# A change to a kernel

A Trainium2 kernel in raw Bass. Each change is traced through the code before it is run; then its result is given, and at the end why.

## The inputs

From the reference program:

~~~python
kernel_name = 'mk_adj_resnorm_d4_adj_64_c667c9'
~~~

The reference program's inputs, by name, type and shape:

~~~text
x: float32 [8, 2048, 64]
adj: float32 [2048, 2048]
L0_gnn_embedding: float32 [2048, 16]
L0_gnn_weight: float32 [16, 3, 64, 64]
L0_gnn_bias: float32 [16, 64]
L1_gnn_a: float32 [128, 1]
L2_gnn_W: float32 [64, 64]
L2_gnn_b: float32 [64]
L3_gnn_intervention_value: float32 [1, 64]
L3_gnn_W1: float32 [64, 128]
L3_gnn_b1: float32 [64]
L3_gnn_W2: float32 [64, 64]
L3_gnn_b2: float32 [64]
~~~

## The kernel

This version passes the check below. Parts that the changes do not touch are left out, as marked.

~~~python
import numpy as np
import concourse.bass as bass
from concourse import mybir
from contextlib import ExitStack
F32 = mybir.dt.float32
F16 = mybir.dt.float16
F8 = mybir.dt.float8e4
I32 = mybir.dt.int32
ALU = mybir.AluOpType
ACT = mybir.ActivationFunctionType
AX = mybir.AxisListType
RED = bass.bass_isa.ReduceOp
NT = 16
B, C, D = 8, 64, 16
BC = B * C
N = 2048
NC = 4
# ... lines 18 to 28 left out
cSG, cISG, cKG = 36, 40, 44
# ... lines 30 to 32 left out
        self.e, self.sem, self.n = e, sem, 0
# ... lines 34 to 44 left out
ENDS = {1: (0, 0), 4: (1, 2), 5: (0, 2), 6: (1, 0)}
PAIR_UNITS = [(i, b + jj) for i, b in ENDS.values() for jj in range(2)]
def ending(n, s, jj):
    i, b = ENDS[s]
    return 2 * (n % 2) + i, b + jj
def place(p, c, j):
    return 16 * (p - 1) + 8 * (c // 2) + PAIR_UNITS.index((c % 2, j))
# ... lines 52 to 60 left out
def middle_order():
    after, rest = {}, {}
# ... lines 63 to 112 left out
    order = []
    for u in range(16):
        c, j = divmod(u, 4)
        beside = []
# ... lines 117 to 131 left out
def last_order(after):
    order = []
    late, half, between = {}, {}, {}
    def at(y, *steps):
        (late if y < 32 else half).setdefault(y if y < 32 else y - 32, []).extend(steps)
    def on(h, *steps):
        half.setdefault(h, []).extend(steps)
# ... lines 139 to 196 left out
    for n, s, jj, h in ((6, 1, 0, 61), (6, 1, 1, 62), (6, 4, 0, 69), (6, 4, 1, 70), (6, 5, 0, 71), (6, 5, 1, 72), (6, 6, 0, 72),
                        (6, 6, 1, 73), (7, 1, 0, 75), (7, 1, 1, 76), (7, 4, 0, 80), (7, 4, 1, 81)):
        on(h, ("F", *ending(n, s, jj)), ("sq", 3, *ending(n, s, jj)))
    def outs(n, s):
        return [("out", *ending(n, s, jj)) for jj in range(2)]
    for n, s, h in ((6, 1, 64), (6, 4, 71), (6, 5, 74), (6, 6, 75), (7, 1, 77)):
        u = ending(n, s, 0)
        on(h, ("var3", *u), ("root3", *u), ("rs3", *u), *outs(n, s))
    r, (u, v), (x, y) = ending(7, 4, 0), [ending(7, 5, jj) for jj in range(2)], [ending(7, 6, jj) for jj in range(2)]
# ... lines 206 to 213 stand in the diff
            order.append(("branch",))
# ... lines 215 to 220 stand in the diff
    return order
def block_of(n, jj, what):
    return 2 * (n % 2) + int(what[1]) - 1, 2 * (int(what[2]) - 1) + jj
def take(n, jj, *whats):
    return [("G", n // 2, *block_of(n, jj, w)) for w in whats]
# ... lines 226 to 230 left out
TAIL = last_order(_rest)
_cut = TAIL.index(("branch",))
BEFORE, AFTER = MIDDLE + TAIL[:_cut], TAIL[_cut + 1:]
def gnn_kernel(nc, x_in, at_in, a_in, embt_in, sm_in, bx_in, w0_in, a12_in, w0bb_in, dr_in, out):
    ctx = ExitStack()
    with ctx:
        def sb(name, shape, dt):
            return ctx.enter_context(nc.sbuf_tensor(name, shape, dt))
        def sem(name):
            return ctx.enter_context(nc.semaphore(name))
# ... lines 241 to 243 left out
        S = sb("S", [128, 2, NC, NT, 128], F16)
        T = sb("T", [128, NC, 2, N], F16)
        X = sb("X", [128, NT, BC], F32)
        R = sb("R", [128, 3, N], F32)
# ... lines 248 to 250 left out
        hat = sb("hat", [128, 2, 6, 128], F16)
# ... lines 252 to 276 left out
        s_small, s_bx, s_w0, s_embed = (sem(f"s_{k}") for k in ("small", "bx", "w0", "embed"))
        s_bm, s_xhi, s_xlo, s_xm, s_cnt, s_xsum, s_xl, s_xc = (
            sem(f"s_{k}") for k in ("bm", "xhi", "xlo", "xm", "cnt", "xsum", "xl", "xc"))
        s_xa = sem("s_xa")
        s_wb, s_wsq, s_wsqr, s_wroot, s_wz, s_whi, s_wlo = (
            sem(f"s_{k}") for k in ("wb", "wsq", "wsqr", "wroot", "wz", "whi", "wlo"))
        s_p1, s_u1h, s_u1, s_nr, s_sign, s_q, s_dg = (
            sem(f"s_{k}") for k in ("p1", "u1h", "u1", "nr", "sign", "q", "dg"))
        s_nbm, s_nb, s_b2b, s_wm, s_wmc, s_abs, s_wn, s_wnc, s_hs, s_hh, s_hl = (
# ... lines 286 to 292 stand in the diff
        s_acc = [sem(f"s_acc{k}") for k in range(2)]
        s_pc, s_fc = sem("s_pc"), sem("s_fc")
        s_sq, s_red, s_var, s_sd, s_rs = (sem(f"s_{k}") for k in ("sq", "red", "var", "sd", "rs"))
        s_n = [sem(f"s_n{k}") for k in range(4)]
        s_sum, s_mean, s_msum, s_neg, s_exp, s_row, s_y1 = (
            sem(f"s_{k}") for k in ("sum", "mean", "msum", "neg", "exp", "row", "y1"))
        s_sh, s_sl = sem("s_sh"), sem("s_sl")
        s_p = sem("s_p")
        s_zh, s_zl, s_w, s_bl, s_y2 = (sem(f"s_{k}") for k in ("zh", "zl", "w", "bl", "y2"))
        s_vt, s_vrow, s_vh, s_vl, s_b2 = (sem(f"s_{k}") for k in ("vt", "vrow", "vh", "vl", "b2"))
        s_d, s_dh, s_dl = (sem(f"s_{k}") for k in ("d", "dh", "dl"))
        s_g, s_ut, s_uh, s_ul = (sem(f"s_{k}") for k in ("g", "ut", "uh", "ul"))
        s_gt, s_gh, s_gl = (sem(f"s_{k}") for k in ("gt", "gh", "gl"))
        s_f, s_y3 = sem("s_f"), sem("s_y3")
# ... lines 307 to 310 left out
        s_cp, s_ad = sem("s_cp"), sem("s_ad")
# ... lines 312 to 315 left out
        def bank(b):
            return PS[:, b * 512:(b + 1) * 512]
        def col(k):
            return cs[:, k:k + 1]
        def grid(ap, n=C):
            return ap.rearrange("p (b c) -> p b c", c=n)
# ... lines 322 to 326 left out
        def chunk(c):
            return slice(128 * c, 128 * c + 128)
        def block(j):
            return slice(512 * j, 512 * j + 512)
        def xpart(c, j):
            return X[:, 4 * j:4 * j + 4, chunk(c)]
        def four(ap):
            return ap.rearrange("p (t d) -> p t d", d=128)
# ... lines 335 to 352 left out
        RT = [flatR[:, 512 * k:512 * k + 512] for k in range(4)]
# ... lines 354 to 362 left out
        ST = T3[:, 2560:2944].rearrange("p (a k n) -> p a k n", a=4, k=3)
        XS = BD[:, :, :].rearrange("p k n -> p (k n)")
        CR = [flatR[:, k:k + C] for k in (5248, 5312, 5536)]
        rk = flatR[:, 5504:5520]
# ... lines 367 to 384 left out
        def half_of(n, what, h, jj):
            if what in ("S1", "S2"):
                return SUM[int(what[1]) - 1][:, h, 4 * jj:4 * jj + 4, :]
            if what == "S3":
                return SUM3[jj][:, h, :, :]
            return spart(h, *block_of(n, jj, "X21" if what == "S4" else what))
        def mask(what, jj):
            i = int(what[1])
            if what[0] == "T":
                return BT[:, i - 1, :, block(jj)]
            return Bm[:, 8 * (i - 1):8 * i, block(2 * (int(what[2]) - 1) + jj)]
        def slot_done(n, s, jj):
            return 16 + 14 * (n - 2) + 2 * s + jj + 1
# ... lines 398 to 406 left out
        CPN = {x: n for n, x in enumerate(y for y in TAIL if y[0] == "t22" or y[0] == "V" and y[2] in (0, 2))}
        ADN = {x: n for n, x in enumerate(y for y in TAIL if y[0] == "V" and y[2] in (1, 3, 4, 5))}
        def cut_before(n, jj, what):
            uses = [(m, i) for m in range(2, n + 1) for i in range(2)
                    if (m, i) < (n, jj) and apart(m, i, what) == apart(n, jj, what)]
            return CN["cut", *uses[-1], what] + 1 if uses else None
        RTW = {}
# ... lines 414 to 419 stand in the diff
                    RTW[x] = held.get(buf)
                    if s in ENDS:
                        held[buf] = place(x[1] // 2, *ending(x[1], s, jj)) + 1
        def rt_buf(s, jj):
            return (2 if s in (2, 5) else 0) + jj
        take_rt()
        def pair_bank(n, s, jj):
            return (2 if s in (1, 3, 5) else 4 if n % 2 == 0 else 0) + jj
        pair_free = {}
        aux_bank, aux_free, z_first = {}, {}, {}
        def z_bank(n):
# ... lines 431 to 436 stand in the diff
            turn = 0
            for step in HEAD + MIDDLE:
                kind, n = step[0], step[1] if len(step) > 1 else 0
                if kind == "mean":
                    b = turn
                    aux_bank[step] = b
                    aux_free[step] = held[b]
                    held[b] = (s_msum, n + 1)
# ... lines 445 to 455 left out
        def take_banks():
            held = {2: (s_u1, 11), 3: (s_wmc, 1), 4: (s_nb, 1), 5: (s_nb, 2), 6: (s_wnc, 1), 7: (s_wnc, 2)}
            for steps, banks in ((HEAD, (3, 4, 5, 6, 7)), (MIDDLE, ()), (TAIL, (3, 4, 5, 6, 7))):
                if steps is TAIL:
                    for b in range(3, 8):
                        held[b] = (s_za, 3 * (last_round(b) + 1))
                if steps is MIDDLE:
                    for b in range(2, 8):
                        z_first[b] = held[b]
                n = 0
                for step in steps:
# ... lines 467 to 472 stand in the diff
                            banks = (6, 7, *((0, 1) if m % 2 == 0 else (4, 5)))
                            for k in range(13, 16) if m == 2 else ():
                                held[product_bank(k)] = (s_zl, k + 1)
                        elif s == 4 and q == 2:
                            banks = (6, 7)
                        if q % 2 == 0:
                            x = pair_bank(m, s, q // 2)
                            pair_free[step] = held[x]
                            held[x] = after_slot(m, s, q // 2)
                        continue
                    if kind == "mean" and steps is MIDDLE:
                        continue
                    elif kind == "mean":
# ... lines 486 to 493 stand in the diff
                        done = (s_tot, 2)
                    elif kind == "t22":
                        done = (s_cp, CPN[step] + 1)
                    else:
                        continue
                    b = banks[n % len(banks)]
                    n += 1
                    aux_bank[step] = b
                    aux_free[step] = held[b]
                    held[b] = done
        def order3(c, j):
            return place(3, c, j) - 32
# ... lines 506 to 515 left out
            if k < 3:
                return (unit_free["P", 0], product_first[1], (s_za, 3 * (last_round(2) + 1)))[k]
            return s_zl, k - 2
        SQN, SQPREV, SQBUF, REDN, VARN, RSN = {}, {}, {}, {}, {}, {}
        def norm_key(x):
            return (3, *x[1:3]) if x[0][-1] == "3" else x[1:]
# ... lines 522 to 527 stand in the diff
                    elif x[1] < 2 or x[1] == 2 and x[2] < 2:
                        buf = 4 + len(SQN) % 4
                    else:
                        buf = (6 if x[1] == 2 else 8) + len(SQN) % 2
                    SQBUF[x[1:]] = buf
                    SQPREV[x[1:]] = held.get(buf)
                    SQN[x[1:]] = len(SQN)
                    held[buf] = x[1:]
                elif x[0] == "red":
                    REDN[x[1:]] = len(REDN)
                elif x[0] in ("var", "root3"):
                    VARN[norm_key(x)] = len(VARN)
                elif x[0] in ("rs", "rs3"):
                    RSN[norm_key(x)] = len(RSN)
        number_norms()
        ORDER3 = [ending(n, s, jj) for n in (6, 7) for s in ENDS for jj in range(2)]
# ... lines 544 to 550 stand in the diff
            return (SQ + SQC)[SQBUF[L, c, j]]
        def st_part(L, c, j, k, m=1):
            if L == 3:
                return ST[:, 2 + order3(c, j) // 2 % 2, k, 8 * (j % 2):8 * (j % 2) + 8 * m]
            return ST[:, (c % 2) + (2 if L == 1 else 0), k, :]
        def sync_head(e):
            def tiles_of_x(k):
                t = XGROUPS[k]
                e.dma_start(X[:, t, :], xr[:, t, :]).then_inc(s_x[k], 16)
# ... lines 560 to 575 left out
            def turned_ax(u):
# ... lines 577 to 580 left out
                for h in range(2):
                    e.dma_start_transpose(spart(h, c, j), T[:, c, h, block(j)]).then_inc(s_t1[j], 16)
# ... lines 583 to 600 left out
            for m in range(6, NT):
                if m == 10:
                    e.dma_start(row_r, dr_in).then_inc(s_dr, 16)
# ... lines 604 to 610 left out
                turned_ax(u)
            e.wait_ge(s_zp, 8 * NT)
            for it in range(NT):
                if it:
                    e.wait_ge(s_sign, it)
# ... lines 616 to 622 stand in the diff
            e.wait_ge(*aux_free[step])
            return bank(aux_bank[step])
        def by_diagonal(e, o, c, j):
            for k in range(4):
                t = 4 * j + k
# ... lines 628 to 635 stand in the diff
                e.matmul(ok, th, hat[:, 0, kind, :], start=True, stop=False)
# ... lines 637 to 646 stand in the diff
                    m = e.matmul(o, stile(h, t, c), Bm[:, t, block(j)], start=(t == 0 and h == 0),
                                 stop=(last and t == NT - 1 and h == 1))
            return m
        def product1(e, v, q):
            c, j = UNITS[v]
# ... lines 652 to 717 left out
        def tensor_steps(e, steps):
            for step in steps:
# ... lines 720 to 724 left out
                elif kind == "Z":
# ... lines 726 to 740 left out
                    for i in range(9):
                        kd, part = divmod(i, 3)
# ... lines 743 to 756 left out
                elif kind == "P":
# ... lines 758 to 771 left out
                    m.then_inc(s_p, 1)
                elif kind == "M":
# ... lines 774 to 777 left out
                    if q % 2 == 0:
                        e.wait_ge(*pair_free[step])
# ... lines 780 to 784 left out
                    for t in range(4):
                        for h in range(2):
                            m = e.matmul(o, half_of(n, what, h, q % 2)[:, t, :], b[:, 4 * (q % 2) + t, :],
                                         start=(s in (0, 1, 3) and q % 2 == 0 and t == 0 and h == 0),
                                         stop=(not last and q % 2 == 1 and t == 3 and h == 1), skip_group_check=s not in (0, 1, 3))
                    if q % 2 == 1:
# ... lines 791 to 796 stand in the diff
                elif kind == "total":
                    o = pe_aux(e, step)
                    e.wait_ge(s_cw, 1)
                    e.matmul(o[:, 0:2], ones[:, :], sums[:, 0, :], start=True, stop=True).then_inc(s_tot, 1)
                elif kind == "W":
                    c, j = step[1:]
                    o = pe_aux(e, step)
                    e.wait_ge(s_zl, 4 * c + j + 1)
                    e.wait_ge(s_hl, 1)
                    by_weight(e, o, c, j, 5).then_inc(s_w, 1)
# ... lines 807 to 811 left out
                elif kind == "G":
                    p, c, j = step[1:]
                    o = pe_aux(e, step)
# ... lines 815 to 817 left out
                    else:
                        e.wait_ge(s_gl, place(p - 1, c, j) + 1)
                    by_weight(e, o, c, j, 2 + min(p - 1, 1)).then_inc(s_g, 1)
                elif kind == "F":
                    c, j = step[1:]
# ... lines 823 to 828 stand in the diff
            for jt in range(NT):
                e.wait_ge(s_x[[jt in range(g.start, g.stop) for g in XGROUPS].index(True)], 16)
                fn(S[:, 0, :, jt, :], four(X[:, jt, :]), ACT.Copy, scale=SX).then_inc(s_xhi, 1)
                if jt:
                    e.wait_ge(s_xm, jt)
                fn(T3[:, 1536:2048], X[:, jt, :], ACT.Square, accum_out=xm[:, jt:jt + 1]).then_inc(s_xm, 1)
                if jt == 8:
                    e.wait_ge(s_wb, 2)
                    fn(WZ[:, 1, :, :].rearrange("p k n -> p (k n)"), w0, ACT.Square, accum_out=wst[:, 0:1]).then_inc(s_wsq, 1)
                elif jt == 10:
                    e.wait_ge(s_wsqr, 1)
                    fn(col(cT3), col(cT3), ACT.Sqrt).then_inc(s_wroot, 1)
                elif jt == 11:
                    e.wait_ge(s_wz, 1)
                    fn(WZ[:, 0, :, :].rearrange("p k n -> p (k n)"), w0, ACT.Copy, scale=col(cZ)).then_inc(s_whi, 1)
            for step in HEAD:
# ... lines 845 to 847 left out
                elif kind == "dg":
                    e.wait_ge(s_q, 1)
                    for t in range(NT):
                        fn(dg[:, t, :], i16[:, :], ACT.Copy, scale=q64[:, t:t + 1]).then_inc(s_dg, 1)
                elif kind == "wn":
                    e.wait_ge(s_hs, 1)
                    fn(hat[:, 0, 4, :], BX[:, 0, :], ACT.Copy, scale=col(cW2))
                    fn(hat[:, 0, 5, :], BX[:, 1, :], ACT.Copy, scale=col(cWL)).then_inc(s_hh, 1)
                elif kind == "F2":
                    act_e2(e, step[1])
        def act_e1(e, n):
            c, j = divmod(n, 2) if n < 8 else UNITS[n - 8]
            b = n if n < 8 else unit_bank["P1", n - 8]
            e.wait_ge(s_f1, n + 1)
# ... lines 862 to 865 left out
            e.activation(T[:, c, 0, block(j)], bank(b), ACT.Copy).then_inc(s_u1h, 1)
        def act_e2(e, u):
            e.wait_ge(s_f2, u + 1)
# ... lines 869 to 872 left out
            e.activation(U2[:, u % 3, 0, :], bank(unit_bank["P2", u]), ACT.Copy).then_inc(s_u2h, 1)
        def scalar_steps(e, steps):
            def fn(o, i, f, **kw):
                return e.activation(o, i, f, **kw)
            for step in steps:
# ... lines 878 to 882 left out
                elif kind == "scales" and step[1] == 1:
                    e.wait_ge(s_xc, NT)
                    e.wait_ge(s_hs, 2)
                    for t in range(2):
                        fn(hat[:, 0, t:4:2, :], BD[:, t::2, :], ACT.Copy,
                           scale=cs[:, cRho64 + t:cRho64 + t + 1]).then_inc(s_hh, 1)
                elif kind == "Z":
# ... lines 890 to 896 left out
                    ps = zpair(2 * n4 + g)
                    for d in range(DV, 8):
                        fn(grid(AT[:, 3 * g + d - DV, :]), ps[:, :, d, :], ACT.Copy,
                           scale=emb[:, it, 8 * g + d:8 * g + d + 1]).then_inc(s_za, 1)
                elif kind == "sq":
                    L, c, j = step[1:]
# ... lines 903 to 905 left out
                    else:
                        e.wait_ge((None, s_y1, s_y2, s_y3)[L], (order3(c, j) if L == 3 else u) + 1)
                    if L == 3 and summed_by_act(c, j):
                        r = order3(c, j) // 2
                        if r >= 2:
                            e.wait_ge(s_rs, RSN[first_of(*ORDER3[2 * r - 4])] + 1)
                            e.wait_ge(s_sq, SQN[L, c, j])
                        o, q = four(sq_buf(L, c, j)), st_part(L, c, j, 0)
                        for i in range(8):
                            t, d = i // 2, slice(64 * (i % 2), 64 * (i % 2) + 64)
                            m = fn(o[:, t, d], X[:, 4 * j + t, 128 * c + d.start:128 * c + d.stop], ACT.Square, accum_out=q[:, i:i + 1])
                        m.then_inc(s_sq, 1)
                        continue
                    if L == 3:
                        e.wait_ge(s_sq, SQN[L, c, j])
                        if order3(c, j) == 15:
                            e.wait_ge(s_red, REDN[(3, *ORDER3[13])] + 1)
# ... lines 923 to 928 stand in the diff
                    e.wait_ge(s_var, VARN[norm_key(step)] + 1)
                    fn(st_part(L, c, j, 1, m), st_part(L, c, j, 2, m), ACT.Sqrt).then_inc(s_sd, 1)
                elif kind == "row_a":
                    e.wait_ge(s_neg, step[1] + 1)
                    fn(ROW[:, 1, :], ROW[:, 1, :], ACT.Exp).then_inc(s_exp, 1)
                elif kind == "split":
                    c, j = step[1:]
                    e.wait_ge(s_p2, 4 * c + 4)
                    e.wait_ge(s_n[1], 4 * c + j + 1)
                    fn(spart(0, c, j), xpart(c, j), ACT.Copy).then_inc(s_sh, 1)
                elif kind == "E":
                    k = step[1]
                    c, j = divmod(k, 4)
                    e.wait_ge(s_p, k + 1)
                    fn(T[:, c, 0, block(j)], bank(product_bank(k)), ACT.Copy, scale=1.0 / EDGE).then_inc(s_zh, 1)
                elif kind == "V" and step[2] in (0, 2, 6):
                    n, s, jj = step[1:]
                    p = n // 2
                    e.wait_ge(s_p, slot_done(n, s, jj))
                    if RTW[step] is not None:
                        e.wait_ge(s_gl, RTW[step])
                    if n == 2 and s < 6:
                        e.wait_ge(s_red, REDN[2, 1 + s, 3] + 1)
                    o, i = RT[rt_buf(s, jj)], bank(pair_bank(n, s, jj))
                    if s == 6:
                        fn(o, i, ACT.Relu, scale=col(cKG + p)).then_inc(s_gt, 1)
                    else:
                        fn(o, i, ACT.Copy, scale=col(cKG + p)).then_inc(s_cp, 1)
                elif kind == "t22":
                    n, jj = step[1:]
                    e.wait_ge(s_t2, 2 * (n - 2) + jj + 1)
                    if RTW[step] is not None:
                        e.wait_ge(s_gl, RTW[step])
                    fn(RT[rt_buf(3, jj)], bank(aux_bank[step]), ACT.Copy, scale=col(cKG + n // 2)).then_inc(s_cp, 1)
                elif kind == "cut":
# ... lines 964 to 968 left out
                    if what in ("S1", "S2", "S3"):
                        if n > 2:
                            e.wait_ge(s_p, slot_done(n - 1, {"S2": 2, "S1": 3, "S3": 4}[what], 1))
                    elif n >= 4:
                        e.wait_ge(s_p, slot_done(n - 2, [x[0] for x in SLOTS].index(what), 1))
# ... lines 974 to 976 left out
                    fn(half_of(n, what, 0, jj), four(made(n, jj, what)), ACT.Copy).then_inc(s_uh, 1)
                elif kind == "v0":
                    c, j = step[1:]
                    e.wait_ge(s_p, 4 * c + 4)
                    e.wait_ge(s_n[2], 4 * c + j + 1)
                    if j == 0:
                        e.wait_ge(s_vt, c + 1)
                        fn(stile(0, 0, c), V0T, ACT.Copy)
                        fn(S[:, 0, c, 1:4, :], X[:, 1:4, chunk(c)], ACT.Copy).then_inc(s_vh, 1)
                    else:
                        fn(spart(0, c, j), xpart(c, j), ACT.Copy).then_inc(s_vh, 1)
                elif kind == "D":
                    c, j = step[1:]
                    e.wait_ge(s_d, 4 * c + j + 1)
                    fn(T[:, c, 0, block(j)], bank(aux_bank[step]), ACT.Copy, scale=1.0 / EDGE).then_inc(s_dh, 1)
                elif kind == "chk":
# ... lines 993 to 997 left out
                    fn(junk_counts, Bm[:, it, :], ACT.Copy, accum_out=cnt[:, it:it + 1]).then_inc(s_cnt, 1)
                elif kind == "ovr":
# ... lines 1000 to 1004 left out
                    fn(junk, rowt, ACT.Relu, bias=nr[:, it:it + 1], accum_out=over[:, it:it + 1]).then_inc(s_over, 1)
                elif kind == "sgn":
                    it = step[1]
                    e.wait_ge(s_over, it + 1)
                    fn(rowt, rowt, ACT.Sign, bias=nr[:, it:it + 1], accum_out=sg1[:, it:it + 1]).then_inc(s_sign, 1)
        def ts(e, o, i, s1, s2, o1, o2=None):
            if o2 is None:
                return e.tensor_scalar(o, i, s1, None, o1)
            return e.tensor_scalar(o, i, s1, s2, o1, o2)
        def edges(e, o, i):
            return e.tensor_scalar(o, i, 0.0, EDGE, ALU.not_equal, ALU.mult, saturate=False)
        def stt(e, o, a, s, b, f, g):
            return e.scalar_tensor_tensor(out=o, in0=a, scalar=s, in1=b, op0=f, op1=g)
        def red(e, o, i, f, absolute=False, negate=False):
            return e.tensor_reduce(o, i, op=f, axis=AX.X, apply_absolute_value=absolute, negate=negate)
        def lo_half(e, o, ps, hi, done, scale=1.0 / EDGE):
            stt(e, o, ps, scale, hi, ALU.mult, ALU.subtract).then_inc(done, 1)
        def scaled(e, c, j):
            v = xpart(c, j).rearrange("p t (b o) -> p t b o", o=C)
            r = st_part(3, c, j, 2).rearrange("p (t b) -> p t b", b=2).unsqueeze(3).broadcast_to([128, 4, 2, C])
            return e.tensor_tensor(v, v, r, ALU.mult)
        def dve_f1(e, n):
# ... lines 1027 to 1029 left out
            stt(e, b, b, 1.0 / EDGE, row_r[:, block(j)], ALU.mult, ALU.mult).then_inc(s_f1, 1)
        def dve_f2(e, u):
            e.wait_ge(s_p2, u + 1)
            b = bank(unit_bank["P2", u])
            stt(e, b, b, 2.0 / EDGE, row_r[:, block(u % 4)], ALU.mult, ALU.mult).then_inc(s_f2, 1)
        def dve_e2(e, u):
            e.wait_ge(s_u2h, u + 1)
            e.tensor_tensor(U2[:, u % 3, 1, :], bank(unit_bank["P2", u]), U2[:, u % 3, 0, :], ALU.subtract).then_inc(s_u2, 1)
        def dve_e1(e, n):
# ... lines 1039 to 1041 left out
            e.tensor_tensor(T[:, c, 1, block(j)], bank(b), T[:, c, 0, block(j)], ALU.subtract).then_inc(s_u1, 1)
# ... lines 1043 to 1047 left out
        def vector_head(e):
# ... lines 1049 to 1110 left out
            for step in HEAD:
# ... lines 1112 to 1134 left out
                elif kind == "wn":
# ... lines 1136 to 1143 left out
                    e.reciprocal(cs[:, cW2:cW2 + 2], cs[:, cW2:cW2 + 2]).then_inc(s_hs, 1)
                    e.wait_ge(s_hh, 1)
                    stt(e, hat[:, 1, 4, :], BX[:, 0, :], col(cW2), hat[:, 0, 4, :], ALU.mult, ALU.subtract)
                    stt(e, hat[:, 1, 5, :], BX[:, 1, :], col(cWL), hat[:, 0, 5, :], ALU.mult, ALU.subtract).then_inc(s_hl, 1)
# ... lines 1148 to 1153 left out
                elif kind == "bounds":
# ... lines 1155 to 1160 left out
                    red(e, fl[:, 3:4], xm[:, :], ALU.max).then_inc(s_fl, 1)
                    vc(ts(e, emb[:, :, :], emb[:, :, :], col(cEz), None, ALU.mult))
        def vector_steps(e, steps, fc):
# ... lines 1164 to 1189 left out
            def high(f, c, j):
                ts(e, T[:, c, 0, block(j)], f, 0.0, None, ALU.max).then_inc(s_gh, 1)
# ... lines 1192 to 1198 left out
            for step in steps:
# ... lines 1200 to 1210 left out
                elif kind == "scales":
# ... lines 1212 to 1219 left out
                    elif step[1] in (2, 3):
                        t = step[1] - 2
                        e.wait_ge(s_hh, 2 + t)
                        stt(e, hat[:, 1, t:4:2, :], BD[:, t::2, :], cs[:, cRho64 + t:cRho64 + t + 1], hat[:, 0, t:4:2, :],
                            ALU.mult, ALU.subtract).then_inc(s_hl, 1)
# ... lines 1225 to 1237 left out
                elif kind == "Z":
# ... lines 1239 to 1245 left out
                    ps = zpair(2 * n4 + g)
                    for d in range(DV):
# ... lines 1248 to 1251 left out
                        if k == 1 and i == 0:
                            if n4 >= 3:
                                e.wait_ge(s_add, n4 - 2)
                            m = ts(e, yv, ps[:, :, d, :], w, None, ALU.mult)
                        else:
# ... lines 1257 to 1262 stand in the diff
                    e.wait_ge(s_sq, SQN[L, c, j] + 1)
                    red(e, o if L == 3 else o[:, 8 * j:8 * j + 8], grid(sq_buf(L, c, j)), ALU.add).then_inc(s_red, 1)
                elif kind == "var":
                    L, c = step[1:]
                    e.wait_ge(s_red, REDN[L, c, 3] + 1)
                    if L < 2 and c >= 2:
                        e.wait_ge(s_n[L], 4 * (c - 1))
                    elif L == 2:
                        e.wait_ge(*((s_n[0], 12 + 4 * c) if c < 2 else (s_n[2], 4 * (c - 1))))
                    a, b = ((1 / 64 / 4096, 1e-5 / 4096), (1 / 64 / 4096, 1e-5), (1 / 64 / 4096, 1e-5))[L]
                    ts(e, st_part(L, c, 0, 2), st_part(L, c, 0, 0), a, b, ALU.mult, ALU.add).then_inc(s_var, 1)
                elif kind == "var3":
                    c, j = step[1:]
                    for i in (j, j + 1):
# ... lines 1277 to 1283 stand in the diff
                elif kind in ("rs", "rs3"):
# ... lines 1285 to 1290 stand in the diff
                    fc(ts(e, s0, s0, -0.5, 1.5, ALU.mult, ALU.add))
                    if L == 2:
                        stt(e, s2, s1, col(cSV), s0, ALU.mult, ALU.mult).then_inc(s_rs, 1)
                    else:
                        e.tensor_tensor(s2, s1, s0, ALU.mult).then_inc(s_rs, 1)
                elif kind == "apply":
                    L, c, j = step[1:]
                    e.wait_ge(s_rs, RSN[L, c] + 1)
                    v = xpart(c, j).rearrange("p t (b o) -> p t b o", o=C)
                    r = st_part(L, c, j, 2)[:, 8 * j:8 * j + 8].rearrange("p (t b) -> p t b", b=2)
                    e.tensor_tensor(v, v, r.unsqueeze(3).broadcast_to([128, 4, 2, C]), ALU.mult).then_inc(s_n[L], 1)
# ... lines 1302 to 1324 left out
                elif kind == "V" and step[2] not in (0, 2):
# ... lines 1326 to 1330 left out
                    else:
                        e.wait_ge(s_p, slot_done(n, s, jj))
                        if s == 4:
                            e.wait_ge(s_ad, ADN["V", n, 3, jj] + 1)
                        else:
                            e.wait_ge(s_cp, CPN[("t22", n, jj) if s == 3 else ("V", n, 0 if s == 1 else 2, jj)] + 1)
                        stt(e, f, bank(pair_bank(n, s, jj)), col(cKG + p), f, ALU.mult, ALU.add).then_inc(s_ad, 1)
                        if s == 3:
                            continue
                        e.wait_ge(s_ad, ADN[step] + 1)
                    c, j = ending(n, s, jj)
                    high(f, c, j)
                    e.wait_ge(s_gh, place(p, c, j) + 1)
                    if s == 6 and n < 7:
                        continue
                    if place(p, c, j):
                        e.wait_ge(s_gl, place(p, c, j))
                    stt(e, T[:, c, 1, block(j)], f, 0.0, T[:, c, 0, block(j)], ALU.max, ALU.subtract).then_inc(s_gl, 1)
                elif kind == "mix":
# ... lines 1350 to 1364 left out
                    e.tensor_tensor(made(n, jj, what), made(n, jj, a), made(n, jj, b),
                                    ALU.add if what == "S1" else ALU.subtract).then_inc(s_mx, 1)
                elif kind == "W":
                    c, j = step[1:]
                    ps = bank(aux_bank[step])
# ... lines 1370 to 1377 left out
                elif kind == "v0t":
                    c = step[1]
                    e.wait_ge(s_n[2], 4 * c + 1)
# ... lines 1381 to 1383 left out
                    stt(e, V0T, X[:, 0, chunk(c)], col(cRest), ROWI, ALU.mult, ALU.add).then_inc(s_vt, 1)
# ... lines 1385 to 1416 left out
                elif kind == "F":
                    c, j = step[1:]
                    ps = bank(aux_bank[step])
                    e.wait_ge(s_f, order3(c, j) + 1)
                    e.wait_ge(s_b2, 4 * c + j + 1)
                    for i in range(4):
                        t = 4 * j + i
                        v = X[:, t, chunk(c)]
                        m = stt(e, v, ps[:, 128 * i:128 * i + 128], rk[:, t:t + 1], v, ALU.mult, ALU.add)
                    m.then_inc(s_y3, 1)
# ... lines 1427 to 1433 stand in the diff
                    e.wait_ge(s_cnt, NT)
                    fc(ts(e, sg1, sg1, float(N), None, ALU.add))
                    fc(stt(e, cw2, cnt, 1.0 / EDGE, sg1, ALU.mult, ALU.subtract))
                    red(e, sums[:, 0, 0:1], cw2, ALU.add)
                    fc(e.tensor_tensor(sg1, sg1, q1, ALU.not_equal))
                    fc(ts(e, over, over, 0.0, None, ALU.not_equal))
                    fc(e.tensor_tensor(over, over, sg1, ALU.add))
                    red(e, sums[:, 0, 1:2], over, ALU.add).then_inc(s_cw, 1)
                elif kind == "verdict":
                    e.wait_ge(s_tot, 1)
                    e.tensor_copy(sums[:, 1, :], bank(aux_bank["total",])[:, 0:2]).then_inc(s_tot, 1)
# ... lines 1445 to 1457 left out
                    red(e, fi[:, :], cs[:, cF - 2:cF + 6], ALU.max).then_inc(s_flag, 1)
        def pool_xs(e, g):
# ... lines 1460 to 1462 left out
            for jt in (2 * g, 2 * g + 1):
# ... lines 1464 to 1466 left out
                e.tensor_tensor(xt, xt, each_b(grid(NB[jt // 8])[:, jt % 8, :]), ALU.add).then_inc(s_xc, 1)
# ... lines 1468 to 1485 left out
        def gpsimd_steps(e, steps, pc):
            def add(o, a, b, f=ALU.add):
                return e.tensor_tensor(o, a, b, f)
            for step in steps:
# ... lines 1490 to 1492 left out
                elif kind == "bt":
                    k, q = divmod(step[1], NT)
                    t, cols = q // 2, slice(512 * (q % 2), 512 * (q % 2) + 512)
# ... lines 1496 to 1505 left out
                    if k == 3 and q == 0:
                        e.wait_ge(s_red, 1 + max(REDN[x] for x in SQN if SQBUF[x] < 4))
# ... lines 1508 to 1524 left out
                elif kind == "sum":
                    c = step[1]
                    e.wait_ge(s_n[0], 4 * c + 2)
# ... lines 1528 to 1532 left out
                    e.wait_ge(s_n[0], 4 * c + 3)
                    pc(add(four(XS), four(XS), xpart(c, 2)))
                    e.wait_ge(s_n[0], 4 * c + 4)
# ... lines 1536 to 1538 left out
                elif kind == "addrow":
                    c, j = step[1:]
                    e.wait_ge(s_row, c + 1)
                    e.wait_ge(s_n[0], 4 * c + j + 1)
                    add(xpart(c, j), xpart(c, j), ROW[:, 0:1, :].broadcast_to([128, 4, 128])).then_inc(s_y1, 1)
                elif kind == "split":
# ... lines 1545 to 1547 left out
                    add(spart(1, c, j), xpart(c, j), spart(0, c, j), ALU.subtract).then_inc(s_sl, 1)
                    e.wait_ge(s_sl, 4 * c + j + 1)
                    add(xv, xv, bc[:, 0:1, :].unsqueeze(1).broadcast_to([128, 4, 2, C])).then_inc(s_bl, 1)
                elif kind == "v0":
                    c, j = step[1:]
                    e.wait_ge(s_vh, 4 * c + j + 1)
                    if j == 0:
                        add(stile(1, 0, c), V0T, stile(0, 0, c), ALU.subtract)
                        add(S[:, 1, c, 1:4, :], X[:, 1:4, chunk(c)], S[:, 0, c, 1:4, :], ALU.subtract).then_inc(s_vl, 1)
                    else:
                        add(spart(1, c, j), xpart(c, j), spart(0, c, j), ALU.subtract).then_inc(s_vl, 1)
                elif kind == "D":
# ... lines 1560 to 1562 left out
                    add(xv, xv, bc[:, 1:2, :].unsqueeze(1).broadcast_to([128, 4, 2, C])).then_inc(s_b2, 1)
                elif kind == "cut":
                    n, jj, what = step[1:]
                    e.wait_ge(s_uh, CN[step] + 1)
                    add(half_of(n, what, 1, jj), four(made(n, jj, what)), half_of(n, what, 0, jj), ALU.subtract).then_inc(s_ul, 1)
                elif kind == "V" and step[1] < 7 and step[2] == 6:
                    n, s, jj = step[1:]
                    k = place(n // 2, *ending(n, s, jj))
                    c, j = ending(n, s, jj)
# ... lines 1572 to 1580 stand in the diff
        V = S[:, :, :, :, :].rearrange("p h c t n -> p (h c t n)").bitcast(F32).rearrange("p (t n) -> p t n", t=NT)
        E = T[:, :, :, :].rearrange("p c h n -> p (c h n)").bitcast(F32).rearrange("p (t n) -> p t n", t=NT)
        W32 = WZ[:, :, :, :].rearrange("p h k n -> p (h k n)").bitcast(F32)
        WB = W32[:, 0:512].rearrange("p (k n) -> p k n", n=128)
        i32 = ROW[:, 0, :]
        ring = [BIG[:, 1024 * k:1024 * k + 1024] for k in range(2)]
# ... lines 1587 to 1596 left out
        def slow_entry(e):
            e.wait_ge(s_p, slot_done(5, 6, 1))
            e.wait_ge(s_gt, 8)
            e.wait_ge(s_gl, 32)
# ... lines 1601 to 1604 left out
        def sync_slow(e):
# ... lines 1606 to 1624 left out
            e.dma_start(X[:, :, :], xr).then_inc(q_lw, 16)
# ... lines 1626 to 1640 left out
            for it in range(NT):
                e.dma_start(orr[:, :, it, :], grid(X[:, it, :], 128)).then_inc(s_out, 16)
# ... lines 1643 to 1737 left out
        def vector_slow(e):
# ... lines 1739 to 1761 left out
            def norm(it):
                xt = grid(X[:, it, :])
                s0, s1, s2 = (ST[:, 0, k, 0:8] for k in range(3))
# ... lines 1765 to 1898 left out
        def _(e):
            gpsimd_head(e)
            pc = Chain(e, s_pc)
# ... lines 1902 to 1916 left out
def kernel(**inputs):
# ... lines 1918 to 1947 left out
    for name, a in host.items():
        a = np.ascontiguousarray(a)
        arrays[name] = a
        args.append(nc.dram_tensor(name, a.shape, mybir.dt.from_np(a.dtype), kind="ExternalInput").ap())
# ... lines 1952 to 1956 left out
~~~

## The check

Each version is built for the chip and then run in the instruction-level simulator with its race detector on. The run must end, and the outputs must be finite and agree with the reference within bounds. A version can fail by a data race, a semaphore race, a deadlock, NaN or inf, wrong values, a read of memory that it has not written, or a refusal by the build. The simulator fills memory that was never written with NaN and refuses most reads of bytes that still belong to an earlier tile.

## Change 1, to the kernel above

~~~diff
--- before.py
+++ after.py
@@ -206,8 +206,8 @@
     on(82, ("var3", *r), ("root3", *r), ("F", *u), ("sq", 3, *u), ("rs3", *r), *outs(7, 4))
     on(83, ("F", *v))
     between[83] = [("F", *x), ("sq", 3, *v), ("red", 3, *v), ("var3", *u)]
-    on(84, ("root3", *u), ("rs3", *u), *outs(7, 5), ("F", *y), ("sq", 3, *x), ("red", 3, *x), ("sq", 3, *y), ("red", 3, *y), ("var3", *x), ("root3", *x),
-       ("rs3", *x), *outs(7, 6))
+    on(84, ("root3", *u), ("Fa",), ("Fb",), ("rs3", *u), *outs(7, 5), ("sq", 3, *x), ("red", 3, *x), ("sqa",), ("sqb",), ("reda",), ("redb",),
+       ("var3", *x), ("root3", *x), ("rs3", *x), *outs(7, 6))
     on(57, ("fin",))
     for h in range(85):
         if h == 56:
@@ -215,6 +215,11 @@
         order += half.get(h, [])
         if h < 84:
             n, s, jj = 2 + h // 14, h % 14 // 2, h % 2
+            if h == 79:
+                order.append(("acc",))
+            if h == 83:
+                order += [("Ma",), ("Va",), ("Mb", 0), *between[h], ("Mb", 1), ("Vb",)]
+                continue
             if s == 3:
                 order.append(("t22", n, jj))
             order += [("M", n, s, 2 * jj)] + between.get(h, []) + [("M", n, s, 2 * jj + 1), ("V", n, s, jj)]
@@ -286,7 +291,7 @@
             sem(f"s_{k}") for k in ("nbm", "nb", "b2b", "wm", "wmc", "abs", "wn", "wnc", "hs", "hh", "hl"))
         s_dx = [sem(f"s_dx{k}") for k in range(DXS)]
         s_t1 = [sem(f"s_t1{k}") for k in range(4)]
-        s_dr, s_f1, s_f2 = (sem(f"s_{k}") for k in ("dr", "f1", "f2"))
+        s_dr, s_f1, s_f2, s_va, s_vf, s_rc, s_next = (sem(f"s_{k}") for k in ("dr", "f1", "f2", "va", "vf", "rc", "next"))
         s_fl, s_flr, s_cw, s_tot, s_flag, s_vc = (sem(f"s_{k}") for k in ("fl", "flr", "cw", "tot", "flag", "vc"))
         s_p2, s_u2h, s_u2, s_sc, s_zp, s_za, s_ab, s_add = (
             sem(f"s_{k}") for k in ("p2", "u2h", "u2", "sc", "zp", "za", "ab", "add"))
@@ -414,6 +419,8 @@
         def take_rt():
             held = {}
             for x in TAIL:
+                if x[0] == "acc":
+                    RTW[x] = held.get(rt_buf(6, 1))
                 if x[0] == "t22" or x[0] == "V":
                     s, jj = (3, x[2]) if x[0] == "t22" else x[2:]
                     buf = rt_buf(s, jj)
@@ -431,6 +438,8 @@
             return 2 + 2 * (n % 3)
         def last_round(b):
             return max(n for n in range(125, 128) if b - z_bank(n) in (0, 1))
+        LAST = ending(7, 6, 1)
+        first, second = slice(0, 256), slice(256, 512)
         unit_bank, unit_free, product_first = {}, {}, {}
         def take_unit_banks():
             held = {b: (s_u1, b + 1) for b in range(3)}
@@ -467,6 +476,10 @@
                     kind = step[0]
                     if step == ("P", 14, 2):
                         banks = (3, 6, 7)
+                    if kind == "Ma":
+                        pair_free[step] = held[pair_bank(7, 6, 1)]
+                        pair_free["Mb", 0], pair_free["Fb",] = held[4], held[5]
+                        continue
                     if kind == "M":
                         m, s, q = step[1:]
                         if s == 0 and q == 0:
@@ -486,8 +499,8 @@
                         done = (s_msum, step[1] + 1)
                     elif kind in ("W", "D"):
                         done = ({"W": s_y2, "D": s_dl}[kind], 4 * step[1] + step[2] + 1)
-                    elif kind == "F":
-                        done = (s_y3, order3(*step[1:]) + 1)
+                    elif kind in ("F", "Fa"):
+                        done = (s_y3, order3(*(step[1:] or LAST)) + 1)
                     elif kind == "G":
                         done = (s_ut, GN[step[1:]] + 1)
                     elif kind == "total":
@@ -522,6 +535,8 @@
         def number_norms():
             held = {}
             for x in MIDDLE + TAIL:
+                if x[0] in ("sqa", "reda"):
+                    x = (x[0][:-1], 3, *LAST)
                 if x[0] == "sq":
                     if x in MIDDLE:
                         buf = len(SQN) % 4
@@ -544,7 +559,7 @@
         def first_of(c, j):
             return (3, c, j) if (3, c, j) in VARN else (3, c, j - 1)
         def by_gpsimd(c, j):
-            return order3(c, j) < 8 or 10 <= order3(c, j) < 14
+            return order3(c, j) < 8 or 10 <= order3(c, j) < 15
         def summed_by_act(c, j):
             return order3(c, j) < 13
         def sq_buf(L, c, j):
@@ -616,7 +631,10 @@
                 e.dma_start(rowt, ar[it]).then_inc(s_land, 16)
         def sync_fast(e):
             for u, (c, j) in enumerate(x[1:] for x in TAIL if x[0] == "out"):
-                e.wait_ge(s_n[3], u + 1)
+                if u == 14:
+                    e.wait_ge(s_next, 1)
+                else:
+                    e.wait_ge(s_n[3], u + 1 if u < 14 else 15)
                 e.dma_start(orr[:, c, 4 * j:4 * j + 4, :], xpart(c, j)).then_inc(s_out, 16)
             e.wait_ge(s_out, 16 * 16)
         def pe_aux(e, step):
@@ -628,8 +646,8 @@
                 e.matmul(o[:, 128 * k:128 * k + 128], stile(0, t, c), dg[:, t, :], start=True, stop=False)
                 m = e.matmul(o[:, 128 * k:128 * k + 128], stile(1, t, c), dg[:, t, :], start=False, stop=True)
             return m
-        def by_weight(e, o, c, j, kind):
-            for k in range(4):
+        def by_weight(e, o, c, j, kind, tiles=range(4)):
+            for k in tiles:
                 t = 4 * j + k
                 ok = o[:, 128 * k:128 * k + 128]
                 th, tl = T[:, c, 0, 128 * t:128 * t + 128], T[:, c, 1, 128 * t:128 * t + 128]
@@ -637,10 +655,19 @@
                 e.matmul(ok, tl, hat[:, 0, kind, :], start=False, stop=False)
                 m = e.matmul(ok, th, hat[:, 1, kind, :], start=False, stop=True)
             return m
-        def beside(e, o, c, j, kd, alone=False, on=False):
-            e.matmul(o, hat[:, 0, kd, :], T[:, c, 0, block(j)], start=alone, stop=False, skip_group_check=on)
-            e.matmul(o, hat[:, 0, kd, :], T[:, c, 1, block(j)], start=False, stop=False, skip_group_check=on)
-            return e.matmul(o, hat[:, 1, kd, :], T[:, c, 0, block(j)], start=False, stop=True, skip_group_check=on)
+        def beside(e, o, c, j, kd, alone=False, on=False, cols=slice(0, 512)):
+            h, l = T[:, c, 0, block(j)][:, cols], T[:, c, 1, block(j)][:, cols]
+            e.matmul(o, hat[:, 0, kd, :], h, start=alone, stop=False, skip_group_check=on)
+            e.matmul(o, hat[:, 0, kd, :], l, start=False, stop=False, skip_group_check=on)
+            return e.matmul(o, hat[:, 1, kd, :], h, start=False, stop=True, skip_group_check=on)
+        def last_slot(e, o, cols, q, alone):
+            b = mask("T4", 1)
+            for t in range(4):
+                for h in range(2):
+                    e.matmul(o, half_of(7, "X22", h, q)[:, t, :], b[:, 4 * q + t, cols],
+                             start=(alone and q == 0 and t == 0 and h == 0), stop=False, skip_group_check=True)
+            if q:
+                beside(e, o, *LAST, 1, on=True, cols=cols).then_inc(s_p, 1)
         def quarter(e, o, c, j, q, last=True):
             for t in range(4 * q, 4 * q + 4):
                 for h in range(2):
@@ -791,6 +818,15 @@
                         if last:
                             m = beside(e, o, *ending(n, s, jj), min(n // 2 - 1, 1), on=s > 1)
                         m.then_inc(s_p, 1)
+                elif kind == "Ma":
+                    e.wait_ge(*pair_free[step])
+                    e.wait_ge(s_va, 1)
+                    for q in range(2):
+                        last_slot(e, bank(pair_bank(7, 6, 1))[:, first], first, q, False)
+                elif kind == "Mb":
+                    if step[1] == 0:
+                        e.wait_ge(*pair_free[step])
+                    last_slot(e, bank(4)[:, second], second, step[1], True)
                 elif kind == "t22":
                     n, jj = step[1:]
                     beside(e, pe_aux(e, step), *ending(n, 4, jj), min(n // 2 - 1, 1), True).then_inc(s_t2, 1)
@@ -823,6 +859,14 @@
                     o = pe_aux(e, step)
                     e.wait_ge(s_gl, place(3, c, j) + 1)
                     by_weight(e, o, c, j, 4).then_inc(s_f, 1)
+                elif kind == "Fa":
+                    o = pe_aux(e, step)
+                    e.wait_ge(s_gl, place(3, *LAST) + 1)
+                    by_weight(e, o, *LAST, 4, (0, 1)).then_inc(s_f, 1)
+                elif kind == "Fb":
+                    e.wait_ge(*pair_free[step])
+                    e.wait_ge(s_gl, place(3, *LAST) + 2)
+                    by_weight(e, bank(5), *LAST, 4, (2, 3)).then_inc(s_f, 1)
         def scalar_head(e):
             def fn(o, i, f, **kw):
                 return e.activation(o, i, f, **kw)
@@ -923,6 +967,23 @@
                     elif SQPREV[L, c, j] is not None:
                         e.wait_ge(s_red, REDN[SQPREV[L, c, j]] + 1)
                     fn(four(sq_buf(L, c, j)), xpart(c, j), ACT.Square).then_inc(s_sq, 1)
+                elif kind in ("sqa", "sqb"):
+                    k = kind == "sqb"
+                    e.wait_ge(s_y3, order3(*LAST) + 1 + k)
+                    if k == 0:
+                        e.wait_ge(s_sq, SQN[(3, *LAST)])
+                        e.wait_ge(s_red, REDN[(3, *ORDER3[13])] + 1)
+                    c, j = LAST
+                    fn(four(sq_buf(3, c, j)[:, second if k else first]), X[:, 4 * j + 2 * k:4 * j + 2 * k + 2, chunk(c)],
+                       ACT.Square).then_inc(s_sq, 1)
+                elif kind == "acc":
+                    e.wait_ge(s_ad, ADN["V", 7, 4, 1] + 1)
+                    if RTW[step] is not None:
+                        e.wait_ge(s_gl, RTW[step])
+                    fn(RT[rt_buf(6, 1)][:, second], bank(pair_bank(7, 6, 1))[:, second], ACT.Copy, scale=col(cKG + 3)).then_inc(s_va, 1)
+                elif kind == "Va":
+                    e.wait_ge(s_p, slot_done(7, 6, 1))
+                    fn(RT[rt_buf(6, 1)][:, first], bank(pair_bank(7, 6, 1))[:, first], ACT.Relu, scale=col(cKG + 3)).then_inc(s_va, 1)
                 elif kind in ("root", "root3") or kind == "var" and step[1] < 2:
                     L, c, j = (*norm_key(step), 0)[:3]
                     m = 2 if L == 3 else 1
@@ -1257,6 +1318,37 @@
                             v = (xv, yv)[k]
                             m = stt(e, v, ps[:, :, d, :], w, v, ALU.mult, ALU.add)
                         m.then_inc(s_acc[k], 1)
+                elif kind in ("reda", "redb"):
+                    k = kind == "redb"
+                    e.wait_ge(s_sq, SQN[(3, *LAST)] + 1 + k)
+                    red(e, st_part(3, *LAST, 0)[:, 4 * k:4 * k + 4], grid(sq_buf(3, *LAST)[:, second if k else first]), ALU.add).then_inc(s_red, 1)
+                elif kind in ("Va", "Vb"):
+                    k = kind == "Vb"
+                    cols = second if k else first
+                    f = RT[rt_buf(6, 1)][:, cols]
+                    c, j = LAST
+                    if k:
+                        e.wait_ge(s_va, 1)
+                        e.wait_ge(s_p, slot_done(7, 6, 1) + 1)
+                        stt(e, f, bank(4)[:, second], col(cKG + 3), f, ALU.mult, ALU.add).then_inc(s_vf, 1)
+                        e.wait_ge(s_vf, 1)
+                    else:
+                        e.wait_ge(s_va, 2)
+                    ts(e, T[:, c, 0, block(j)][:, cols], f, 0.0, None, ALU.max).then_inc(s_gh, 1)
+                    e.wait_ge(s_gh, place(3, c, j) + 1 + k)
+                    e.wait_ge(s_gl, place(3, c, j) + k)
+                    stt(e, T[:, c, 1, block(j)][:, cols], f, 0.0, T[:, c, 0, block(j)][:, cols], ALU.max, ALU.subtract).then_inc(s_gl, 1)
+                elif kind in ("Fa", "Fb"):
+                    k = kind == "Fb"
+                    c, j = LAST
+                    ps = bank(5 if k else aux_bank["Fa",])
+                    e.wait_ge(s_f, order3(c, j) + 1 + k)
+                    e.wait_ge(s_b2, 4 * c + j + 1)
+                    for i in (2 * k, 2 * k + 1):
+                        t = 4 * j + i
+                        v = X[:, t, chunk(c)]
+                        m = stt(e, v, ps[:, 128 * i:128 * i + 128], rk[:, t:t + 1], v, ALU.mult, ALU.add)
+                    m.then_inc(s_y3, 1)
                 elif kind == "red":
                     L, c, j = step[1:]
                     o = st_part(L, c, j, 0)
@@ -1277,7 +1369,7 @@
                         if summed_by_act(c, i):
                             e.wait_ge(s_sq, SQN[3, c, i] + 1)
                         else:
-                            e.wait_ge(s_red, REDN[3, c, i] + 1)
+                            e.wait_ge(s_red, REDN[3, c, i] + (2 if (c, i) == LAST else 1))
                     r = order3(c, j) // 2
                     e.wait_ge(*((s_n[1], 16) if r < 2 else (s_n[3], 2 * r - 2)))
                     ts(e, st_part(3, c, j, 2, 2), st_part(3, c, j, 0, 2), 1 / 64, col(cEps), ALU.mult, ALU.add).then_inc(s_var, 1)
@@ -1285,6 +1377,11 @@
                     L, c, j = (*norm_key(step), 0)[:3]
                     e.wait_ge(s_sd, VARN[norm_key(step)] + 1)
                     s0, s1, s2 = (st_part(L, c, j, k, 2 if L == 3 else 1) for k in range(3))
+                    if L == 3 and order3(c, j) == 12:
+                        e.reciprocal(s1, s1).then_inc(s_rc, 1)
+                        continue
+                    if L == 3 and order3(c, j) == 14:
+                        e.wait_ge(s_rs, RSN[(3, *ORDER3[12])] + 1)
                     fc(e.reciprocal(s1, s1))
                     fc(e.tensor_tensor(s0, s1, s1, ALU.mult))
                     fc(e.tensor_tensor(s0, s0, s2, ALU.mult))
@@ -1427,7 +1524,7 @@
                 elif kind == "out" and not by_gpsimd(*step[1:]):
                     c, j = step[1:]
                     e.wait_ge(s_rs, RSN[first_of(c, j)] + 1)
-                    e.wait_ge(s_n[3], order3(c, j))
+                    e.wait_ge(s_n[3], min(order3(c, j), 14))
                     scaled(e, c, j).then_inc(s_n[3], 1)
                 elif kind == "flags":
                     e.wait_ge(s_sign, NT)
@@ -1572,9 +1669,19 @@
                     e.wait_ge(s_gh, k + 1)
                     e.wait_ge(s_gl, k)
                     add(T[:, c, 1, block(j)], RT[rt_buf(s, jj)], T[:, c, 0, block(j)], ALU.subtract).then_inc(s_gl, 1)
+                elif kind == "rs3" and order3(*step[1:]) == 12:
+                    s0, s1, s2 = (st_part(3, *step[1:], k, 2) for k in range(3))
+                    e.wait_ge(s_rc, 1)
+                    pc(add(s0, s1, s1, ALU.mult))
+                    pc(add(s0, s0, s2, ALU.mult))
+                    pc(e.tensor_scalar(s0, s0, -0.5, 1.5, ALU.mult, ALU.add))
+                    add(s2, s1, s0, ALU.mult).then_inc(s_rs, 1)
                 elif kind == "out" and by_gpsimd(*step[1:]):
                     c, j = step[1:]
                     e.wait_ge(s_rs, RSN[first_of(c, j)] + 1)
+                    if order3(c, j) == 14:
+                        scaled(e, c, j).then_inc(s_next, 1)
+                        continue
                     e.wait_ge(s_n[3], order3(c, j))
                     scaled(e, c, j).then_inc(s_n[3], 1)
         BIG = BW[:, :].bitcast(F32)
~~~

### Trace

1. The hunks, in order.
- The step list splits the last unit: "Fa/Fb", "sqa/sqb", "reda/redb" at 84, `("acc",)` at h == 79, and "Ma", "Va", "Mb", "Vb" at h == 83.
- New semaphores are s_va, s_vf, s_rc, s_next.
- `take_rt` gives "acc" a wait from `held`. LAST, `first` and `second` are defined.
- `take_banks` gives Ma, Mb and Fb waits on banks 1, 4 and 5, and Fa an aux bank.
- `number_norms` counts sqa and reda under LAST. `by_gpsimd` now takes order 14, and `sync_fast` waits on s_next for it.
- `by_weight` and `beside` gain tile and column arguments. `last_slot` is new.
- Tensor, scalar, vector and Pool handlers follow for the new steps. rs3 of order 12 is split between Vector and Pool.

2. LAST. `ending(7, 6, 1)` has ENDS[6] = (1, 0), so c = 2*1+1 = 3 and j = 1. PAIR_UNITS runs (0,0),(0,1),(1,2),(1,3),(0,2),(0,3),(1,0),(1,1), so (1,1) is index 7. place(3, 3, 1) = 32+8+7 = 47 and order3 = 15. `slot_done(7, 6, 1)` = 16+70+12+1+1 = 100. Ma raises s_p to 100 and Mb to 101, and Va and Vb wait for exactly those values.

3. Position of "acc". For h = 79, n = 2+79//14 = 7, h%14 = 9, s = 4 and jj = 1. The append stands ahead of the line that adds `("M", 7, 4, 2)`, `("M", 7, 4, 3)` and `("V", 7, 4, 1)`. So in TAIL "acc" precedes the V step whose result it waits for.
ScalarE has no branch for V with s = 4, so it blocks at acc until VectorE raises s_ad. VectorE needs s_p from TensorE and s_ad from ("V", 7, 3, 1). Neither printed wait needs a later ScalarE step. The printed lines fill `between` only at 83, and no cycle is shown.

4. Which buffer does acc write, and who last reads it? It writes `RT[rt_buf(6, 1)][:, second]`. `rt_buf` gives 0 + jj = 1 for every s outside (2, 5), hence RT[1], columns 256 to 511. t22(7,1) and V for s = 1, 3, 4 with jj = 1 map to RT[1] as well.
For s = 4 the assignment of `f` is left out. The s = 3 step continues from t22's copy in `RT[rt_buf(3, jj)]`, s = 4 waits for the s_ad of step 3, and both run `stt(e, f, bank(...), col(cKG + p), f, ...)`. `take_rt` also records `held[buf]` for s = 4 under rt_buf(4, 1) = 1. So f is RT[1].

5. The RTW value. `take_rt` walks TAIL in order. At "acc", held[1] was last set by the latest ENDS step on buffer 1, which is ("V", 7, 1, 1): ending = (2, 1), place = 32+8+1 = 41, held = 42. The entry of ("V", 7, 4, 1) is set only afterwards: ending = (3, 3), index 3, place 43, held = 44. So RTW[acc] = 42, while the last reader of RT[1] before the overwrite is finished only at s_gl = 44.

6. Does acc's other wait cover the gap? acc has `e.wait_ge(s_ad, ADN["V", 7, 4, 1] + 1)`. That increment belongs to the stt that writes f. After it VectorE does `e.wait_ge(s_ad, ADN[step] + 1)`, then `high(f, c, j)`, which reads f with `ALU.max`. It then waits s_gh and runs `stt(e, T[:, c, 1, block(j)], f, 0.0, T[:, c, 0, block(j)], ..., ALU.subtract).then_inc(s_gl, 1)`, which reads f again and brings s_gl to 44.
The same s_ad value releases both VectorE's reads and ScalarE's write. acc needs s_gl >= 42, which was reached at slot 1, long before. The Trainium skill's overview says the engines run in parallel and synchronise only through semaphores. Nothing orders acc's write of RT[1] columns 256 to 511 after the two reads of f. This stays open: a write after read without an order.

7. Could another wait stand between? acc has only these two waits, and no earlier ScalarE step shown waits for the end of ("V", 7, 4, 1). The old V(7,6,1) waited RTW = 44, and the new Va has no such wait, only `s_p`. So Va does not make up for it either. The race is real on any schedule: VectorE must still run two instructions in series, while acc starts at the same increment.

8. Bank 1 for acc. `pair_bank(7, 6, 1)` = 0+1 = 1. VectorE's read of it in V(7,4,1) ends at the s_ad that acc awaits. TensorE returns to bank 1 in Ma, after `e.wait_ge(s_va, 1)`. Slots 5 use banks 2 and 3. This closes.

9. Ma, Va, Mb. Ma accumulates on columns 0 to 255 of bank 1 with start False. Its bits are set by slots 0, 2 and 4, so it adds. Mb opens bank 4 with start True at q == 0 after held[4]. For m = 7 the aux banks become (6, 7) from s == 4, q == 2, so aux outputs after that stay off 4 and 5. ScalarE reads bank 1 while TensorE writes bank 4: distinct banks. Vb waits s_va 1 and s_p 101 before bank 4. Closed.

10. Halves downstream. Va raises s_gh and s_gl to 48, Vb to 49. Fa waits place+1 = 48 for tiles 0 and 1, Fb 49 for the rest. by_weight tile t reads T columns 128t, so tiles 4 and 5 fall in the first half. Fb's bank 5 differs from Fa's 6 or 7. s_f and s_y3 go to 16 and 17, matching the sqa and sqb waits.

11. Outputs. Order 14 moves to Pool and raises s_next. Order 15 waits s_n[3] >= 14 and brings it to 15. Sync waits s_next 1 and then 15. The rs3 of order 12 passes s_rc to Pool, and order 14 waits for that s_rs. These close.

12. Weighing: one fault stands. acc's ScalarE write of RT[1], second half, is unordered against VectorE's reads in ("V", 7, 4, 1), because the wait is 42 where 44 is needed. With the race detector on, this should be reported before any value is compared.

Verdict before the run: it fails with a data race (chance of passing: 6 in 100).

### Result

The version failed with a data race.

~~~text
RaceCondition: Single-core race (core 0)
WRITE(R) without proper synchronization with prior op READ(R) which is DVE instruction #1622, but this WRITE is only synchronized with DVE instructions through #1621.
Prior Instruction I-33797 : DVE TensorScalarPtr wait:S[s_ad]>=46 out=[dt.float16@T_set+13824:[[16384, 128], [1, 512]]] in=[dt.float32@R_set+512:[[6144, 128], [1, 512]], 0] op0=AluOpType.max reverse0=False op1=AluOpType.bypass reverse1=False apply_transpose=False is_tensor_scalar_addr=False is_scalar_tensor_tensor=False is_tensor_tensor_scan=False negate_second_output=False  update:S[s_gh]++1
Current Instruction I-36444 : ACT Activation wait:S[s_gl]>=42 out=[dt.float32@R_set+768:[[6144, 128], [1, 256]]] in=[dt.float32@PS_set+768:[[4096, 128], [1, 256]], 0, dt.float32@cs_set+47:[[56, 128], [1, 1]], 0] func=ActivationFunctionType.Copy  update:S[s_va]++1
~~~

## Trying a fix

Steps 5 and 6 found this fault. The message's `wait:S[s_gl]>=42` is ScalarE's write at "acc"; its `ALU.max` read of `R` is `high` in ("V", 7, 4, 1). Placing "acc" after that step makes `take_rt` record 44, which covers both reads.

~~~diff
--- before.py
+++ after.py
@@ -216,5 +216,5 @@
         if h < 84:
             n, s, jj = 2 + h // 14, h % 14 // 2, h % 2
-            if h == 79:
+            if h == 80:
                 order.append(("acc",))
             if h == 83:
~~~

At h == 80 the walk has passed ("V", 7, 4, 1), so `held[1]` is 44 and "acc" waits for the last read of RT[1]. Ma and Va follow through s_va and s_p. ScalarE now takes the steps of half[80] first, which depend on earlier work only as far as printed. The remaining risk is a second fault in the new half-unit steps that the race hid; on the printed counts none shows. Chance of passing: 87 in 100.

The patched version passed the check.

The run confirms that with "acc" at h == 80 the check reports no race, deadlock or wrong value; the patched version was not run on a chip. The patch cures the fault and keeps the split of the last unit. ScalarE now reaches "acc" only behind its steps of half[80]. Part of half[80] may come from left-out lines, so the forecast's word covers only the printed steps.

## Why change 1 failed

The deciding rule is in the Trainium skill's overview: engines run in parallel and are ordered by semaphores alone, so a write on another engine must be ordered after the last read, and a wait for a count that also releases the reader does not do that. Before change 1, V(7,6,1) wrote RT[1] only after its own RTW, 44. A chip could be harmed too: the low half could be formed from overwritten f (not run).

The trace in hindsight. The verdict before the run was right, by the right cause. Steps 5 and 6 decided it. The message confirms the pair, the 42 and the s_ad value, recounted as 8 entries for each of n = 2 to 6, making 40, plus six in n = 7, so 46.

Step 4 inferred f as RT[1] although its assignment is left out; `R_set+512` in the message settles that. Step 3 showed no cycle; in the failing run acc came to its write at the old place, so its waits were met there and no cycle held it. The trace named no second fault, and the patched version's run showed none.

To carry over. When a new step takes its wait from a table filled by walking the step list, check which entry is latest at the place where the step is inserted, and whether that count comes after the last read of the buffer, not only after its last write.
